# Layernorm-ReLU two-branch graph convolution, three linear layers, merge, and residual

A Trainium2 kernel in raw Bass, and a series of changes to it. Each change is traced through the code, then its result is given.

The kernel works on eight groups of 512 output rows, each aggregated over eight adjacency tiles that pass through a four-slot ring. The scalar, vector and gpsimd engines split adjacency, features, weights and activations into high and low float32r parts. The tensor engine sums three of the four cross products into the PSUM banks `acc`, `layer_ps` and `merge_ps`. Group 0 is aggregated while the features are prepared and layernormed; each later trip aggregates group g while the layers, merge and residual of group g - 1 are interleaved between its tiles. All cross-engine order comes from counting semaphores: `tile_used` and `adj_lo_done` free ring slots, `acc_done`, `act_full_done`, `act_lo_done` and `layer_done` chain the layers, and `merge_done` and `y_done` chain the output.

## The reference

~~~python
import numpy as np
import jax
import jax.numpy as jnp
def _softmax(x, axis=-1):
    return jax.nn.softmax(x, axis=axis)
def _gelu(x):
    return jax.nn.gelu(x, approximate=True)
def _silu(x):
    return jax.nn.silu(x)
def _sigmoid(x):
    return jax.nn.sigmoid(x)
def _layernorm(x, axis=-1, eps=1e-05):
    m = jnp.mean(x, axis=axis, keepdims=True)
    v = jnp.var(x, axis=axis, keepdims=True)
    return (x - m) / jnp.sqrt(v + eps)
def _scatter_add(tgt, idx, src, axis=0):
    return tgt.at[idx].add(src)
def _segment_sum(src, seg, n):
    return jax.ops.segment_sum(src, seg, n)
kernel_name = 'mk_adj_preln_d1_adj_r2_4c57ce'
def setup_inputs(seed: int=0):
    np.random.seed(seed)
    _w = jnp.asarray
    def _rec_inputs():
        import jax
        import jax.numpy as jnp
        _gk = jax.random.key(seed)
        x = -0.0005207 + 1.001 * jax.random.normal(jax.random.fold_in(_gk, 1), (4096, 128), jnp.float32)
        _a = jax.random.bernoulli(jax.random.fold_in(_gk, 2), 0.00390625, (4096, 4096))
        _a = jnp.logical_or(_a, jnp.eye(4096, dtype=bool))
        _af = _a.astype(jnp.float32)
        _af = _af * jax.random.uniform(jax.random.fold_in(_gk, 3), (4096, 4096), jnp.float32, 0.05, 1)
        adj = _af
        return (x, adj)
    x, adj = _rec_inputs()
    def _L0_gnn_setup():
        import jax, jax.numpy as jnp
        import numpy as np
        N = 4096
        D = 128
        L = 3
        def _cxin_conv(x, a, eps, W, b):
            ax = a @ x
            h = ax + (1.0 + eps[0]) * ax
            for i in range(L):
                h = jax.nn.relu(h @ W[i].T + b[i])
            return h
        key = jax.random.key(seed)
        ks = jax.random.split(key, 8)
        s = 1.0 / np.sqrt(D)
        return {'x1': jax.random.normal(ks[0], (N, D), jnp.float32), 'x2': jax.random.normal(ks[1], (N, D), jnp.float32), 'G1': jax.random.uniform(ks[2], (N, N), jnp.float32), 'G2': jax.random.uniform(ks[3], (N, N), jnp.float32), 'eps1': jnp.zeros((1,), jnp.float32), 'eps2': jnp.zeros((1,), jnp.float32), 'W1': jax.random.normal(ks[4], (L, D, D), jnp.float32) * s, 'b1': jnp.zeros((L, D), jnp.float32), 'W2': jax.random.normal(ks[5], (L, D, D), jnp.float32) * s, 'b2': jnp.zeros((L, D), jnp.float32), 'Wm': jax.random.normal(ks[6], (D, 2 * D), jnp.float32) * (1.0 / np.sqrt(2 * D)), 'bm': jnp.zeros((D,), jnp.float32)}
    _L0_gnn_all = _L0_gnn_setup()
    _L0_gnn_in = {k: v for k, v in _L0_gnn_all.items() if k in ('x2', 'eps1', 'eps2', 'W1', 'b1', 'W2', 'b2', 'Wm', 'bm')}
    del _L0_gnn_all
    return {'x': x, 'adj': adj, 'L0_gnn_x2': _L0_gnn_in['x2'], 'L0_gnn_eps1': _L0_gnn_in['eps1'], 'L0_gnn_eps2': _L0_gnn_in['eps2'], 'L0_gnn_W1': _L0_gnn_in['W1'], 'L0_gnn_b1': _L0_gnn_in['b1'], 'L0_gnn_W2': _L0_gnn_in['W2'], 'L0_gnn_b2': _L0_gnn_in['b2'], 'L0_gnn_Wm': _L0_gnn_in['Wm'], 'L0_gnn_bm': _L0_gnn_in['bm']}
def reference(x, adj, L0_gnn_x2, L0_gnn_eps1, L0_gnn_eps2, L0_gnn_W1, L0_gnn_b1, L0_gnn_W2, L0_gnn_b2, L0_gnn_Wm, L0_gnn_bm):
    import jax
    import jax.numpy as jnp
    def _L0_gnn_ref(x1, x2, G1, G2, eps1, eps2, W1, b1, W2, b2, Wm, bm):
        import jax, jax.numpy as jnp
        import numpy as np
        N = 4096
        D = 128
        L = 3
        def _cxin_conv(x, a, eps, W, b):
            ax = a @ x
            h = ax + (1.0 + eps[0]) * ax
            for i in range(L):
                h = jax.nn.relu(h @ W[i].T + b[i])
            return h
        out1 = _cxin_conv(x1, G1, eps1, W1, b1)
        out2 = _cxin_conv(x2, G2, eps2, W2, b2)
        merged = jnp.concatenate((out1, out2), axis=1)
        return merged @ Wm.T + bm
    h = jnp.maximum(_layernorm(x, axis=-1), 0.0)
    x = x + _L0_gnn_ref(h, L0_gnn_x2, adj, adj, L0_gnn_eps1, L0_gnn_eps2, L0_gnn_W1, L0_gnn_b1, L0_gnn_W2, L0_gnn_b2, L0_gnn_Wm, L0_gnn_bm)
    return x
_drawn_inputs = setup_inputs
def setup_inputs(seed=0):
    import zlib
    import numpy as np
    out = dict(_drawn_inputs(seed))
    spreads = {'L0_gnn_b1': (0.0, 0.301), 'L0_gnn_b2': (0.0, 0.302), 'L0_gnn_bm': (0.0, 0.1)}
    factors = {}
    for name, (base, spread) in spreads.items():
        noise = np.random.default_rng([zlib.crc32(name.encode()), seed]).standard_normal(out[name].shape)
        drawn = base * np.exp(spread * noise) if base else spread * noise
        out[name] = jnp.asarray(drawn.astype(out[name].dtype))
    for name, factor in factors.items():
        out[name] = (out[name] * factor).astype(out[name].dtype)
    return out
~~~

## The kernel

This version passes the check below.

~~~python
from contextlib import ExitStack
import concourse.bass as bass
from concourse import mybir
F32 = mybir.dt.float32
F32R = mybir.dt.float32r
ALU = mybir.AluOpType
ACT = mybir.ActivationFunctionType
P = 128
ROWS = 512
KB_TILE = 4
RING = 4
STAGE = 2
LAYERS = 3
LN_EPS = 1e-5
X2, H = 0, 1
def gnn_kernel(nc, adj_tiles, x, x2, x_t, weights_t, biases, eps, out_t):
    GROUPS, TILES = adj_tiles.shape[0], adj_tiles.shape[1]
    KBS = TILES * KB_TILE
    TILE_COLS = KB_TILE * ROWS
    CHUNK = KB_TILE * P
    MATS = 2 * LAYERS + 2
    EVACS = 2 * (LAYERS + 1)
    assert x.shape == (P, KBS * P) and GROUPS * ROWS == x_t.shape[1] and TILES % RING == 0
    with ExitStack() as ctx:
        def sb(name, shape, dt=F32):
            return ctx.enter_context(nc.sbuf_tensor(name, shape, dt))
        def bank(name):
            return ctx.enter_context(nc.psum_tensor(name, [P, ROWS], F32))
        def sem(name):
            return ctx.enter_context(nc.semaphore(name))
        adj_raw = sb("adj_raw", [P, RING, TILE_COLS])
        adj_hi = sb("adj_hi", [P, RING, TILE_COLS], F32R)
        adj_lo = sb("adj_lo", [P, RING, TILE_COLS], F32R)
        feat_hi = sb("feat_hi", [P, 2, KBS * P], F32R)
        feat_lo = sb("feat_lo", [P, 2, KBS * P], F32R)
        x2_raw = sb("x2_raw", [P, STAGE, CHUNK])
        x_raw = sb("x_raw", [P, STAGE, CHUNK])
        x_norm = sb("x_norm", [P, CHUNK])
        stats = sb("stats", [P, KB_TILE, 6])
        mean_var = sb("mean_var", [P, KB_TILE, 2])
        variance = sb("variance", [P, KB_TILE])
        root = sb("root", [P, KB_TILE])
        root_inv = sb("root_inv", [P, KB_TILE])
        half_quot = sb("half_quot", [P, KB_TILE])
        std = sb("std", [P, KB_TILE])
        rstd = sb("rstd", [P, KB_TILE])
        w_raw = sb("w_raw", [P, MATS * P])
        w_hi = sb("w_hi", [P, MATS * P], F32R)
        w_lo = sb("w_lo", [P, MATS * P], F32R)
        bias = sb("bias", [P, 2 * LAYERS + 1])
        eps_sb = sb("eps_sb", [P, 2])
        agg_scale = sb("agg_scale", [P, 2])
        act_hi = sb("act_hi", [P, 2, ROWS], F32R)
        act_lo = sb("act_lo", [P, 2, ROWS], F32R)
        act_full = sb("act_full", [P, 2, ROWS])
        x_res = sb("x_res", [P, ROWS])
        y_sb = sb("y_sb", [P, ROWS])
        acc = [bank("acc_x2"), bank("acc_h")]
        layer_ps = [[bank(f"layer_ps{i}{b}") for b in (X2, H)] for i in range(2)]
        merge_ps = bank("merge_ps")
        adj_landed = [sem(f"adj_landed{s}") for s in range(RING)]
        x2_landed = [sem(f"x2_landed{s}") for s in range(STAGE)]
        x_landed = [sem(f"x_landed{s}") for s in range(STAGE)]
        w_landed = sem("w_landed")
        small_landed = sem("small_landed")
        x_res_landed = sem("x_res_landed")
        adj_hi_done = sem("adj_hi_done")
        adj_lo_done = sem("adj_lo_done")
        tile_used = sem("tile_used")
        x2_hi_done = sem("x2_hi_done")
        x2_lo_done = sem("x2_lo_done")
        h_hi_done = sem("h_hi_done")
        h_lo_done = sem("h_lo_done")
        stats_done = sem("stats_done")
        moments_done = sem("moments_done")
        variance_done = sem("variance_done")
        root_done = sem("root_done")
        std_step = sem("std_step")
        norm_done = sem("norm_done")
        w_hi_done = sem("w_hi_done")
        w_lo_done = sem("w_lo_done")
        scale_part = sem("scale_part")
        scale_done = sem("scale_done")
        acc_done = [sem("acc_x2_done"), sem("acc_h_done")]
        layer_done = sem("layer_done")
        merge_done = sem("merge_done")
        act_hi_done = sem("act_hi_done")
        act_lo_done = sem("act_lo_done")
        act_full_done = sem("act_full_done")
        y_done = sem("y_done")
        stored = sem("stored")
        def mat(w, i):
            return w[:, i * P:(i + 1) * P]
        def layer_mat(i, b):
            return i if b == H else LAYERS + i
        def layer_bias(i, b):
            return bias[:, layer_mat(i, b):layer_mat(i, b) + 1]
        def chunk(feat, b, c):
            return feat[:, b, c * CHUNK:(c + 1) * CHUNK]
        def uses(g, t):
            return g * (TILES // RING) + t // RING + 1
        block = ctx.enter_context(nc.Block())
        @block.sync
        def _(sp):
            def load_tile(g, t, reused):
                if reused:
                    sp.wait_ge(adj_lo_done, g * TILES + (t - RING + 1))
                sp.dma_start(adj_raw[:, t % RING, :], adj_tiles[g, t]).then_inc(adj_landed[t % RING], 16)
            for c in range(TILES):
                if c >= STAGE:
                    sp.wait_ge(x2_hi_done, c - STAGE + 1)
                    sp.wait_ge(x2_lo_done, c - STAGE + 1)
                sp.dma_start(x2_raw[:, c % STAGE, :], x2[:, c * CHUNK:(c + 1) * CHUNK]).then_inc(x2_landed[c % STAGE], 16)
                load_tile(0, c, c >= RING)
                if c >= STAGE:
                    sp.wait_ge(norm_done, c - STAGE + 1)
                sp.dma_start(x_raw[:, c % STAGE, :], x[:, c * CHUNK:(c + 1) * CHUNK]).then_inc(x_landed[c % STAGE], 16)
            with sp.Fori(1, GROUPS) as g:
                for t in range(TILES):
                    load_tile(g, t, True)
        @block.gpsimd
        def _(pool):
            pool.dma_start(eps_sb[:, :], eps.to_broadcast([P, 2])).then_inc(small_landed, 16)
            pool.dma_start(bias[:, :], biases).then_inc(small_landed, 16)
            pool.dma_start(w_raw[:, :], weights_t).then_inc(w_landed, 16)
            for c in range(TILES):
                pool.wait_ge(x2_landed[c % STAGE], 16 * (c // STAGE + 1))
                pool.wait_ge(x2_hi_done, c + 1)
                pool.tensor_tensor(chunk(feat_lo, X2, c), x2_raw[:, c % STAGE, :], chunk(feat_hi, X2, c),
                                   ALU.subtract).then_inc(x2_lo_done, 1)
        @block.scalar
        def _(act):
            def split_tile(g, t, reused):
                act.wait_ge(adj_landed[t % RING], 16 * uses(g, t))
                if reused:
                    act.wait_ge(tile_used, g * TILES + (t - RING + 1))
                act.activation(adj_hi[:, t % RING, :], adj_raw[:, t % RING, :], ACT.Copy).then_inc(adj_hi_done, 1)
            def take_aggregate(g, b):
                act.wait_ge(acc_done[b], g + 1)
                act.activation(act_full[:, b, :], acc[b][:, :], ACT.Copy,
                               scale=agg_scale[:, b:b + 1]).then_inc(act_full_done, 1)
            def take_layer(g, i, b):
                act.wait_ge(layer_done, g * (2 * LAYERS) + (2 * i + b + 1))
                act.activation(act_full[:, b, :], layer_ps[i % 2][b][:, :], ACT.Relu,
                               bias=layer_bias(i, b)).then_inc(act_full_done, 1)
            def rows(g):
                return bass.ds(g * ROWS, ROWS)
            def load_residual(g):
                act.dma_start(x_res[:, :], x_t[:, rows(g)]).then_inc(x_res_landed, 16)
            def store(g):
                act.wait_ge(y_done, g + 1)
                act.dma_start(out_t[:, rows(g)], y_sb[:, :]).then_inc(stored, 16)
            load_residual(0)
            for c in range(TILES):
                act.wait_ge(x2_landed[c % STAGE], 16 * (c // STAGE + 1))
                act.activation(chunk(feat_hi, X2, c), x2_raw[:, c % STAGE, :], ACT.Copy).then_inc(x2_hi_done, 1)
                act.wait_ge(variance_done, c + 1)
                act.activation(root[:, :], variance[:, :], ACT.Sqrt).then_inc(root_done, 1)
                split_tile(0, c, c >= RING)
                act.wait_ge(norm_done, c + 1)
                act.activation(chunk(feat_hi, H, c), x_norm[:, :], ACT.Relu).then_inc(h_hi_done, 1)
                if c == 0:
                    act.wait_ge(small_landed, 32)
                    act.wait_ge(w_landed, 16)
                    act.activation(w_hi[:, :], w_raw[:, :], ACT.Copy).then_inc(w_hi_done, 1)
            act.wait_ge(scale_done, 2)
            with act.Fori(1, GROUPS) as g:
                for t in range(TILES):
                    split_tile(g, t, True)
                    if t == 1:
                        for b in (X2, H):
                            take_aggregate(g - 1, b)
                    if 3 <= t < 3 + LAYERS:
                        for b in (X2, H):
                            take_layer(g - 1, t - 3, b)
                store(g - 1)
                load_residual(g)
            for b in (X2, H):
                take_aggregate(GROUPS - 1, b)
            for i in range(LAYERS):
                for b in (X2, H):
                    take_layer(GROUPS - 1, i, b)
            store(GROUPS - 1)
            act.wait_ge(stored, 16 * GROUPS)
        @block.vector
        def _(dve):
            def split_tile(g, t, reused):
                dve.wait_ge(adj_hi_done, g * TILES + (t + 1))
                if reused:
                    dve.wait_ge(tile_used, g * TILES + (t - RING + 1))
                dve.tensor_tensor(adj_lo[:, t % RING, :], adj_raw[:, t % RING, :], adj_hi[:, t % RING, :],
                                  ALU.subtract).then_inc(adj_lo_done, 1)
            def split_activations(g, i):
                for b in (X2, H):
                    dve.wait_ge(act_full_done, g * EVACS + (2 * i + b + 1))
                    dve.tensor_copy(act_hi[:, b, :], act_full[:, b, :]).then_inc(act_hi_done, 1)
                    dve.wait_ge(act_hi_done, g * EVACS + (2 * i + b + 1))
                    dve.tensor_tensor(act_lo[:, b, :], act_full[:, b, :], act_hi[:, b, :],
                                      ALU.subtract).then_inc(act_lo_done, 1)
            def residual(g, first):
                dve.wait_ge(merge_done, g + 1)
                dve.wait_ge(x_res_landed, 16 * (g + 1))
                if not first:
                    dve.wait_ge(stored, 16 * g)
                dve.scalar_tensor_tensor(out=y_sb[:, :], in0=merge_ps[:, :], scalar=bias[:, 2 * LAYERS:2 * LAYERS + 1],
                                         in1=x_res[:, :], op0=ALU.add, op1=ALU.add).then_inc(y_done, 1)
            dve.wait_ge(small_landed, 32)
            for n, b in enumerate((H, X2)):
                dve.tensor_scalar(agg_scale[:, b:b + 1], eps_sb[:, n:n + 1], 1.0, 1.0, ALU.add,
                                  ALU.add).then_inc(scale_done, 1)
            for c in range(TILES):
                dve.wait_ge(x_landed[c % STAGE], 16 * (c // STAGE + 1))
                xc = x_raw[:, c % STAGE, :]
                for k in range(KB_TILE):
                    dve.bn_stats(stats[:, k, :], xc[:, k * P:(k + 1) * P]).then_inc(stats_done, 1)
                dve.wait_ge(stats_done, KB_TILE * (c + 1))
                for k in range(KB_TILE):
                    dve.bn_aggr(mean_var[:, k, :], stats[:, k, :]).then_inc(moments_done, 1)
                dve.wait_ge(moments_done, KB_TILE * (c + 1))
                dve.tensor_scalar(variance[:, :], mean_var[:, :, 1], LN_EPS, None, ALU.add).then_inc(variance_done, 1)
                split_tile(0, c, c >= RING)
                dve.wait_ge(root_done, c + 1)
                dve.reciprocal(root_inv[:, :], root[:, :]).then_inc(std_step, 1)
                dve.wait_ge(std_step, 4 * c + 1)
                dve.scalar_tensor_tensor(out=half_quot[:, :], in0=variance[:, :], scalar=0.5, in1=root_inv[:, :],
                                         op0=ALU.mult, op1=ALU.mult).then_inc(std_step, 1)
                dve.wait_ge(std_step, 4 * c + 2)
                dve.scalar_tensor_tensor(out=std[:, :], in0=root[:, :], scalar=0.5, in1=half_quot[:, :],
                                         op0=ALU.mult, op1=ALU.add).then_inc(std_step, 1)
                dve.wait_ge(std_step, 4 * c + 3)
                dve.reciprocal(rstd[:, :], std[:, :]).then_inc(std_step, 1)
                dve.wait_ge(std_step, 4 * c + 4)
                for k in range(KB_TILE):
                    last = dve.tensor_scalar(x_norm[:, k * P:(k + 1) * P], xc[:, k * P:(k + 1) * P], mean_var[:, k, 0:1],
                                             rstd[:, k:k + 1], ALU.subtract, ALU.mult)
                last.then_inc(norm_done, 1)
                dve.wait_ge(norm_done, c + 1)
                dve.wait_ge(h_hi_done, c + 1)
                dve.scalar_tensor_tensor(out=chunk(feat_lo, H, c), in0=x_norm[:, :], scalar=0.0, in1=chunk(feat_hi, H, c),
                                         op0=ALU.max, op1=ALU.subtract).then_inc(h_lo_done, 1)
                if c == 0:
                    dve.wait_ge(w_landed, 16)
                    dve.wait_ge(w_hi_done, 1)
                    dve.tensor_tensor(w_lo[:, :], w_raw[:, :], w_hi[:, :], ALU.subtract).then_inc(w_lo_done, 1)
            with dve.Fori(1, GROUPS) as g:
                for t in range(TILES):
                    split_tile(g, t, True)
                    if t == 1:
                        split_activations(g - 1, 0)
                    if 3 <= t < 3 + LAYERS:
                        split_activations(g - 1, t - 2)
                    if t == 3 + LAYERS:
                        residual(g - 1, False)
            for i in range(LAYERS + 1):
                split_activations(GROUPS - 1, i)
            residual(GROUPS - 1, False)
        @block.tensor
        def _(pe):
            def aggregate(g, t, prologue):
                pe.wait_ge(adj_hi_done, g * TILES + (t + 1))
                for b in (X2, H):
                    if prologue:
                        pe.wait_ge((x2_hi_done, h_hi_done)[b], t + 1)
                        pe.wait_ge((x2_lo_done, h_lo_done)[b], t + 1)
                    elif t == 0:
                        pe.wait_ge(act_full_done, (g - 1) * EVACS + (b + 1))
                    for lo_tile in (False, True):
                        if lo_tile and b == X2:
                            pe.wait_ge(adj_lo_done, g * TILES + (t + 1))
                        for k in range(KB_TILE):
                            rows = (adj_lo if lo_tile else adj_hi)[:, t % RING, k * ROWS:(k + 1) * ROWS]
                            kb = t * KB_TILE + k
                            for feat in (feat_hi,) if lo_tile else (feat_hi, feat_lo):
                                mm = pe.matmul(acc[b][:, :], feat[:, b, kb * P:(kb + 1) * P], rows,
                                               start=(kb == 0 and not lo_tile and feat is feat_hi),
                                               stop=(kb == KBS - 1 and lo_tile))
                    if t == TILES - 1:
                        mm.then_inc(acc_done[b], 1)
                    if b == H and t < TILES - 1:
                        mm.then_inc(tile_used, 1)
                if t == TILES - 1:
                    pe.wait_ge(acc_done[H], g + 1)
                    pe.nop().then_inc(tile_used, 1)
            def product(out, terms):
                parts = [(mat(w, i), a[:, b, :]) for w, a in ((w_hi, act_hi), (w_lo, act_hi), (w_hi, act_lo))
                         for i, b in terms]
                for n, (w, a) in enumerate(parts):
                    mm = pe.matmul(out[:, :], w, a, start=(n == 0), stop=(n == len(parts) - 1))
                return mm
            def layer(g, i):
                for b in (X2, H):
                    pe.wait_ge(act_lo_done, g * EVACS + (2 * i + b + 1))
                    product(layer_ps[i % 2][b], [(layer_mat(i, b), b)]).then_inc(layer_done, 1)
            def merge(g, first):
                pe.wait_ge(act_lo_done, g * EVACS + EVACS)
                if not first:
                    pe.wait_ge(y_done, g)
                product(merge_ps, [(2 * LAYERS + 1, X2), (2 * LAYERS, H)]).then_inc(merge_done, 1)
            for t in range(TILES):
                aggregate(0, t, True)
            pe.wait_ge(w_hi_done, 1)
            pe.wait_ge(w_lo_done, 1)
            with pe.Fori(1, GROUPS) as g:
                for t in range(TILES):
                    aggregate(g, t, False)
                    if 1 <= t < 1 + LAYERS:
                        layer(g - 1, t - 1)
                    if t == 1 + LAYERS:
                        merge(g - 1, False)
            for i in range(LAYERS):
                layer(GROUPS - 1, i)
            merge(GROUPS - 1, False)
def kernel(x, adj, L0_gnn_x2, L0_gnn_eps1, L0_gnn_eps2, L0_gnn_W1, L0_gnn_b1, L0_gnn_W2, L0_gnn_b2, L0_gnn_Wm,
           L0_gnn_bm):
    import numpy as np
    import concourse.bacc as bacc
    from concourse.bass_utils import run_bass_kernel_spmd
    x, adj, x2 = np.asarray(x), np.asarray(adj), np.asarray(L0_gnn_x2)
    n, d = x.shape
    groups, tiles = n // ROWS, n // (P * KB_TILE)
    adj_tiles = np.ascontiguousarray(
        adj.reshape(groups, ROWS, P, tiles, KB_TILE).transpose(0, 3, 2, 4, 1)).reshape(groups, tiles, P, KB_TILE * ROWS)
    w1, w2, wm = np.asarray(L0_gnn_W1), np.asarray(L0_gnn_W2), np.asarray(L0_gnn_Wm)
    weights_t = np.concatenate([w.T for w in w1] + [w.T for w in w2] + [wm[:, :d].T, wm[:, d:].T], axis=1)
    biases = np.concatenate([np.asarray(L0_gnn_b1).T, np.asarray(L0_gnn_b2).T, np.asarray(L0_gnn_bm)[:, None]], axis=1)
    eps = np.concatenate([np.asarray(L0_gnn_eps1), np.asarray(L0_gnn_eps2)])[None, :]
    arrays = {
        "adj_tiles": adj_tiles,
        "x": np.ascontiguousarray(x).reshape(P, -1),
        "x2": np.ascontiguousarray(x2).reshape(P, -1),
        "x_t": np.ascontiguousarray(x.T),
        "weights_t": np.ascontiguousarray(weights_t),
        "biases": np.ascontiguousarray(biases),
        "eps": np.ascontiguousarray(eps),
    }
    nc = bacc.Bacc("TRN2", target_bir_lowering=False, num_devices=1)
    args = [nc.dram_tensor(name, a.shape, mybir.dt.from_np(a.dtype), kind="ExternalInput").ap()
            for name, a in arrays.items()]
    args.append(nc.dram_tensor("y_t", (d, n), F32, kind="ExternalOutput").ap())
    gnn_kernel(nc, *args)
    r = run_bass_kernel_spmd(nc, [arrays], core_ids=[0])
    return np.ascontiguousarray(r.results[0]["y_t"].T)
~~~

## The check

Each version is built for the chip and then run in the instruction-level simulator with its race detector on. The run must end, and the outputs must be finite and agree with the reference within bounds. A version can fail by a data race (a PSUM bank conflict among them), a semaphore race, a deadlock, NaN or inf, wrong values, a read of memory that it has not written, or a refusal by the build. The simulator fills memory that was never written with NaN and refuses most reads of bytes that still belong to an earlier tile.

## Change 1, to the kernel above

~~~diff
--- before.py
+++ after.py
@@ -263,7 +263,7 @@
                         pe.wait_ge((x2_hi_done, h_hi_done)[b], t + 1)
                         pe.wait_ge((x2_lo_done, h_lo_done)[b], t + 1)
                     elif t == 0:
-                        pe.wait_ge(act_full_done, (g - 1) * EVACS + (b + 1))
+                        pe.wait_ge(act_lo_done, (g - 1) * EVACS + (b + 1))
                     for lo_tile in (False, True):
                         if lo_tile and b == X2:
                             pe.wait_ge(adj_lo_done, g * TILES + (t + 1))
@@ -282,8 +282,8 @@
                     pe.wait_ge(acc_done[H], g + 1)
                     pe.nop().then_inc(tile_used, 1)
             def product(out, terms):
-                parts = [(mat(w, i), a[:, b, :]) for w, a in ((w_hi, act_hi), (w_lo, act_hi), (w_hi, act_lo))
-                         for i, b in terms]
+                parts = [(mat(w, i), a[:, b, :]) for i, b in terms
+                         for w, a in ((w_hi, act_hi), (w_lo, act_hi), (w_hi, act_lo))]
                 for n, (w, a) in enumerate(parts):
                     mm = pe.matmul(out[:, :], w, a, start=(n == 0), stop=(n == len(parts) - 1))
                 return mm
~~~

At t == 0 `aggregate` now waits on `act_lo_done` instead of `act_full_done`, and `product` lists its matmuls term by term rather than operand pair by operand pair. Two things are to be checked: whether the awaited `act_lo_done` count is reachable before `aggregate(g, 0)` and implies `acc[b]` has been read, and whether `merge_ps` still receives every part in one accumulation group.

`EVACS` is 8, so `split_activations(g - 1, 0)` brings `act_lo_done` to `(g - 1) * 8 + 1` for X2 and one more for H. It stands at t == 1 of vector body g, behind two `split_tile` calls whose `tile_used` waits are 8g - 3 and 8g - 2. Group g - 1 alone brings that count to 8g. The scalar engine passes the same two waits, and `take_aggregate(g - 1, b)` then needs `acc_done[b]` at g, raised by `aggregate(g - 1, 7)`. Nothing here needs `aggregate(g, 0)`, so the count is reachable. Each subtract that raises it stands behind `dve.wait_ge(act_full_done, ...)` for the same count, raised by the activation that reads `acc[b]`. The Trainium skill's PSUM page makes both queues strict FIFO, so the count implies the read.

`merge` passes two terms, giving six parts. `start` is true only at n == 0 and `stop` only at n == 5, so the same six products add into `merge_ps` in another order. `act_lo_done` at `g * EVACS + EVACS` precedes all six. A one-term `layer` call keeps its list unchanged.

Verdict: it passes the check.

Result: the version passed the check.

## Change 2, to the kernel above

~~~diff
--- before.py
+++ after.py
@@ -63,7 +63,6 @@
         x_landed = [sem(f"x_landed{s}") for s in range(STAGE)]
         w_landed = sem("w_landed")
         small_landed = sem("small_landed")
-        x_res_landed = sem("x_res_landed")
         adj_hi_done = sem("adj_hi_done")
         adj_lo_done = sem("adj_lo_done")
         tile_used = sem("tile_used")
@@ -88,7 +87,7 @@
         act_lo_done = sem("act_lo_done")
         act_full_done = sem("act_full_done")
         y_done = sem("y_done")
-        stored = sem("stored")
+        res_in_y_out = sem("res_in_y_out")
         def mat(w, i):
             return w[:, i * P:(i + 1) * P]
         def layer_mat(i, b):
@@ -146,10 +145,10 @@
             def rows(g):
                 return bass.ds(g * ROWS, ROWS)
             def load_residual(g):
-                act.dma_start(x_res[:, :], x_t[:, rows(g)]).then_inc(x_res_landed, 16)
+                act.dma_start(x_res[:, :], x_t[:, rows(g)]).then_inc(res_in_y_out, 16)
             def store(g):
                 act.wait_ge(y_done, g + 1)
-                act.dma_start(out_t[:, rows(g)], y_sb[:, :]).then_inc(stored, 16)
+                act.dma_start(out_t[:, rows(g)], y_sb[:, :]).then_inc(res_in_y_out, 16)
             load_residual(0)
             for c in range(TILES):
                 act.wait_ge(x2_landed[c % STAGE], 16 * (c // STAGE + 1))
@@ -181,7 +180,7 @@
                 for b in (X2, H):
                     take_layer(GROUPS - 1, i, b)
             store(GROUPS - 1)
-            act.wait_ge(stored, 16 * GROUPS)
+            act.wait_ge(res_in_y_out, 16 * 2 * GROUPS)
         @block.vector
         def _(dve):
             def split_tile(g, t, reused):
@@ -197,11 +196,9 @@
                     dve.wait_ge(act_hi_done, g * EVACS + (2 * i + b + 1))
                     dve.tensor_tensor(act_lo[:, b, :], act_full[:, b, :], act_hi[:, b, :],
                                       ALU.subtract).then_inc(act_lo_done, 1)
-            def residual(g, first):
+            def residual(g):
                 dve.wait_ge(merge_done, g + 1)
-                dve.wait_ge(x_res_landed, 16 * (g + 1))
-                if not first:
-                    dve.wait_ge(stored, 16 * g)
+                dve.wait_ge(res_in_y_out, 16 * (2 * g + 1))
                 dve.scalar_tensor_tensor(out=y_sb[:, :], in0=merge_ps[:, :], scalar=bias[:, 2 * LAYERS:2 * LAYERS + 1],
                                          in1=x_res[:, :], op0=ALU.add, op1=ALU.add).then_inc(y_done, 1)
             dve.wait_ge(small_landed, 32)
@@ -250,10 +247,10 @@
                     if 3 <= t < 3 + LAYERS:
                         split_activations(g - 1, t - 2)
                     if t == 3 + LAYERS:
-                        residual(g - 1, False)
+                        residual(g - 1)
             for i in range(LAYERS + 1):
                 split_activations(GROUPS - 1, i)
-            residual(GROUPS - 1, False)
+            residual(GROUPS - 1)
         @block.tensor
         def _(pe):
             def aggregate(g, t, prologue):
@@ -291,10 +288,8 @@
                 for b in (X2, H):
                     pe.wait_ge(act_lo_done, g * EVACS + (2 * i + b + 1))
                     product(layer_ps[i % 2][b], [(layer_mat(i, b), b)]).then_inc(layer_done, 1)
-            def merge(g, first):
+            def merge(g):
                 pe.wait_ge(act_lo_done, g * EVACS + EVACS)
-                if not first:
-                    pe.wait_ge(y_done, g)
                 product(merge_ps, [(2 * LAYERS + 1, X2), (2 * LAYERS, H)]).then_inc(merge_done, 1)
             for t in range(TILES):
                 aggregate(0, t, True)
@@ -306,10 +301,10 @@
                     if 1 <= t < 1 + LAYERS:
                         layer(g - 1, t - 1)
                     if t == 1 + LAYERS:
-                        merge(g - 1, False)
+                        merge(g - 1)
             for i in range(LAYERS):
                 layer(GROUPS - 1, i)
-            merge(GROUPS - 1, False)
+            merge(GROUPS - 1)
 def kernel(x, adj, L0_gnn_x2, L0_gnn_eps1, L0_gnn_eps2, L0_gnn_W1, L0_gnn_b1, L0_gnn_W2, L0_gnn_b2, L0_gnn_Wm,
            L0_gnn_bm):
     import numpy as np
~~~

The residual loads and output stores now share one semaphore, `res_in_y_out`, and `merge` no longer waits on `y_done`. Two things are to be checked: whether `16 * (2 * g + 1)` is reached only when the load into `x_res` and every earlier store from `y_sb` have landed, and whether `merge(g)` writes `merge_ps` only after `residual(g - 1)` has read it.

The scalar engine issues `load_residual(0)`, then `store(g - 1)` and `load_residual(g)` per trip, then the last store; each DMA adds 16. `store(g)` waits for `y_done` at g + 1, which `residual(g)` itself raises, and load g + 1 stands behind that store. So while `residual(g)` waits, only loads 0 to g and stores 0 to g - 1 can have been issued: 2g + 1 DMAs, at most `16 * (2 * g + 1)`. The threshold equals that maximum, so it needs all 16 from each. Load g overwrites `x_res` only behind `y_done` at g, after `residual(g - 1)` has read it. The closing wait is 256, eight loads plus eight stores.

`merge(g)` waits for `act_lo_done` at 8g + 8. Those last eight increments follow `act_full_done` counts above 8g, which begin with `take_aggregate(g, b)`. On the scalar engine that call comes after `store(g - 1)`, which, before `load_residual(g)` ends body g, runs `act.wait_ge(y_done, g + 1)` with g - 1, hence count g. `y_done` at g means `residual(g - 1)` has finished reading `merge_ps`, so the write follows the read.

Verdict: it passes the check.

Result: the version passed the check.

## Change 3, on top of change 2

~~~diff
--- before.py
+++ after.py
@@ -162,7 +162,6 @@
                     act.wait_ge(small_landed, 32)
                     act.wait_ge(w_landed, 16)
                     act.activation(w_hi[:, :], w_raw[:, :], ACT.Copy).then_inc(w_hi_done, 1)
-            act.wait_ge(scale_done, 2)
             with act.Fori(1, GROUPS) as g:
                 for t in range(TILES):
                     split_tile(g, t, True)
~~~

The scalar engine's wait on `scale_done` ahead of its group loop is removed, while the vector engine still increments that semaphore. Two things are to be checked: whether both columns of `agg_scale` are ordered before `take_aggregate` by the scalar engine's remaining waits on vector work, and whether `scale_done` may be incremented with no wait on it left in the kernel.

The vector engine writes the two columns of `agg_scale` in its first two `tensor_scalar` instructions, after `dve.wait_ge(small_landed, 32)`, and never writes them again. Behind them, chunk 0 runs four `bn_stats`, a wait for `stats_done` at 4, four `bn_aggr`, a wait for `moments_done` at 4, and the add that raises `variance_done`. The scalar engine passes `act.wait_ge(variance_done, c + 1)` and `act.wait_ge(norm_done, c + 1)` for all eight chunks before its group loop. Its first read of `agg_scale` is `take_aggregate(0, b)` at t == 1 of trip 1. The Trainium skill's PSUM page says that the VectorE queue is strict FIFO and that an engine-attached increment fires on completion. `variance_done` at 1 therefore puts both columns in place, seven chunks before that read.

`.then_inc(scale_done, 1)` runs twice, once per column, and leaves the semaphore at 2. An increment holds up no engine; a semaphore's count holds an engine at a `wait_ge` line, and no engine now compares this count. The semaphore is used for nothing else, so its value cannot satisfy another wait early.

Verdict: it passes the check.

Result: the version passed the check.

## Change 4, on top of change 2

~~~diff
--- before.py
+++ after.py
@@ -260,7 +260,7 @@
                         pe.wait_ge((x2_hi_done, h_hi_done)[b], t + 1)
                         pe.wait_ge((x2_lo_done, h_lo_done)[b], t + 1)
                     elif t == 0:
-                        pe.wait_ge(act_full_done, (g - 1) * EVACS + (b + 1))
+                        pe.wait_ge(act_lo_done, (g - 1) * EVACS + (b + 1))
                     for lo_tile in (False, True):
                         if lo_tile and b == X2:
                             pe.wait_ge(adj_lo_done, g * TILES + (t + 1))
~~~

At t == 0 `aggregate` now waits on `act_lo_done`, from the vector engine, where it waited on `act_full_done`, from the scalar engine. Two things are to be checked: whether the count `(g - 1) * EVACS + (b + 1)` implies that `take_aggregate` has read `acc[b]`, and whether `split_activations(g - 1, 0)` can finish without any signal from `aggregate(g, 0)`.

For `i` = 0, the vector engine's subtract in `split_activations(g - 1, 0)` raises `act_lo_done` to `(g - 1) * 8 + 1` for X2 and to `+ 2` for H. Before it, on the same engine, stands `dve.wait_ge(act_full_done, g * EVACS + (2 * i + b + 1))`, which with g - 1 is the same number. That `act_full_done` count is raised by the activation in `take_aggregate(g - 1, b)`, the only reader of `acc[b]`, and the scalar queue is strict FIFO. The new wait therefore contains the old one, and `acc[b]` has been read.

`split_activations(g - 1, 0)` runs at t == 1 of vector body g. The `split_tile` calls ahead of it, on both engines, wait for `tile_used` at 8g - 3 and 8g - 2, and the loads for t 0 and 1 wait for `adj_lo_done` at the same numbers. Group g - 1 takes both counts to 8g. `take_aggregate` then needs `acc_done[b]` at g, from `aggregate(g - 1, 7)`. No signal of `aggregate(g, 0)` is among these, so the tensor engine's wait is always met.

Verdict: it passes the check.

Result: the version passed the check.

## Change 5, to the kernel above

~~~diff
--- before.py
+++ after.py
@@ -128,6 +128,20 @@
                 pool.wait_ge(x2_hi_done, c + 1)
                 pool.tensor_tensor(chunk(feat_lo, X2, c), x2_raw[:, c % STAGE, :], chunk(feat_hi, X2, c),
                                    ALU.subtract).then_inc(x2_lo_done, 1)
+            def rows(g):
+                return bass.ds(g * ROWS, ROWS)
+            def load_residual(g):
+                pool.dma_start(x_res[:, :], x_t[:, rows(g)]).then_inc(x_res_landed, 16)
+            def store(g):
+                pool.wait_ge(y_done, g + 1)
+                pool.nop()
+                pool.dma_start(out_t[:, rows(g)], y_sb[:, :]).then_inc(stored, 16)
+            load_residual(0)
+            store(0)
+            with pool.Fori(1, GROUPS) as g:
+                load_residual(g)
+                store(g)
+            pool.wait_ge(stored, 16 * GROUPS)
         @block.scalar
         def _(act):
             def split_tile(g, t, reused):
@@ -135,22 +149,18 @@
                 if reused:
                     act.wait_ge(tile_used, g * TILES + (t - RING + 1))
                 act.activation(adj_hi[:, t % RING, :], adj_raw[:, t % RING, :], ACT.Copy).then_inc(adj_hi_done, 1)
-            def take_aggregate(g, b):
+            def split_aggregate(g, b, first):
                 act.wait_ge(acc_done[b], g + 1)
-                act.activation(act_full[:, b, :], acc[b][:, :], ACT.Copy,
-                               scale=agg_scale[:, b:b + 1]).then_inc(act_full_done, 1)
-            def take_layer(g, i, b):
+                if first:
+                    act.wait_ge(scale_done, 1)
+                else:
+                    act.wait_ge(merge_done, g)
+                act.activation(act_hi[:, b, :], acc[b][:, :], ACT.Copy,
+                               scale=agg_scale[:, b:b + 1]).then_inc(act_hi_done, 1)
+            def split_layer(g, i, b):
                 act.wait_ge(layer_done, g * (2 * LAYERS) + (2 * i + b + 1))
-                act.activation(act_full[:, b, :], layer_ps[i % 2][b][:, :], ACT.Relu,
-                               bias=layer_bias(i, b)).then_inc(act_full_done, 1)
-            def rows(g):
-                return bass.ds(g * ROWS, ROWS)
-            def load_residual(g):
-                act.dma_start(x_res[:, :], x_t[:, rows(g)]).then_inc(x_res_landed, 16)
-            def store(g):
-                act.wait_ge(y_done, g + 1)
-                act.dma_start(out_t[:, rows(g)], y_sb[:, :]).then_inc(stored, 16)
-            load_residual(0)
+                act.activation(act_hi[:, b, :], layer_ps[i % 2][b][:, :], ACT.Relu,
+                               bias=layer_bias(i, b)).then_inc(act_hi_done, 1)
             for c in range(TILES):
                 act.wait_ge(x2_landed[c % STAGE], 16 * (c // STAGE + 1))
                 act.activation(chunk(feat_hi, X2, c), x2_raw[:, c % STAGE, :], ACT.Copy).then_inc(x2_hi_done, 1)
@@ -163,25 +173,20 @@
                     act.wait_ge(small_landed, 32)
                     act.wait_ge(w_landed, 16)
                     act.activation(w_hi[:, :], w_raw[:, :], ACT.Copy).then_inc(w_hi_done, 1)
-            act.wait_ge(scale_done, 2)
             with act.Fori(1, GROUPS) as g:
                 for t in range(TILES):
                     split_tile(g, t, True)
                     if t == 1:
                         for b in (X2, H):
-                            take_aggregate(g - 1, b)
+                            split_aggregate(g - 1, b, False)
                     if 3 <= t < 3 + LAYERS:
                         for b in (X2, H):
-                            take_layer(g - 1, t - 3, b)
-                store(g - 1)
-                load_residual(g)
+                            split_layer(g - 1, t - 3, b)
             for b in (X2, H):
-                take_aggregate(GROUPS - 1, b)
+                split_aggregate(GROUPS - 1, b, False)
             for i in range(LAYERS):
                 for b in (X2, H):
-                    take_layer(GROUPS - 1, i, b)
-            store(GROUPS - 1)
-            act.wait_ge(stored, 16 * GROUPS)
+                    split_layer(GROUPS - 1, i, b)
         @block.vector
         def _(dve):
             def split_tile(g, t, reused):
@@ -190,11 +195,18 @@
                     dve.wait_ge(tile_used, g * TILES + (t - RING + 1))
                 dve.tensor_tensor(adj_lo[:, t % RING, :], adj_raw[:, t % RING, :], adj_hi[:, t % RING, :],
                                   ALU.subtract).then_inc(adj_lo_done, 1)
-            def split_activations(g, i):
-                for b in (X2, H):
-                    dve.wait_ge(act_full_done, g * EVACS + (2 * i + b + 1))
-                    dve.tensor_copy(act_hi[:, b, :], act_full[:, b, :]).then_inc(act_hi_done, 1)
-                    dve.wait_ge(act_hi_done, g * EVACS + (2 * i + b + 1))
+            def split_aggregate(g, b):
+                dve.wait_ge(act_hi_done, g * EVACS + (b + 1))
+                dve.scalar_tensor_tensor(out=act_lo[:, b, :], in0=acc[b][:, :], scalar=agg_scale[:, b:b + 1],
+                                         in1=act_hi[:, b, :], op0=ALU.mult, op1=ALU.subtract).then_inc(act_lo_done, 1)
+            def split_layer(g, i):
+                for b in (X2, H):
+                    dve.wait_ge(layer_done, g * (2 * LAYERS) + (2 * i + b + 1))
+                    dve.tensor_scalar(act_full[:, b, :], layer_ps[i % 2][b][:, :], layer_bias(i, b), 0.0,
+                                      ALU.add, ALU.max).then_inc(act_full_done, 1)
+                for b in (X2, H):
+                    dve.wait_ge(act_full_done, g * (2 * LAYERS) + (2 * i + b + 1))
+                    dve.wait_ge(act_hi_done, g * EVACS + (2 * (i + 1) + b + 1))
                     dve.tensor_tensor(act_lo[:, b, :], act_full[:, b, :], act_hi[:, b, :],
                                       ALU.subtract).then_inc(act_lo_done, 1)
             def residual(g, first):
@@ -246,13 +258,16 @@
                 for t in range(TILES):
                     split_tile(g, t, True)
                     if t == 1:
-                        split_activations(g - 1, 0)
+                        for b in (X2, H):
+                            split_aggregate(g - 1, b)
                     if 3 <= t < 3 + LAYERS:
-                        split_activations(g - 1, t - 2)
+                        split_layer(g - 1, t - 3)
                     if t == 3 + LAYERS:
                         residual(g - 1, False)
-            for i in range(LAYERS + 1):
-                split_activations(GROUPS - 1, i)
+            for b in (X2, H):
+                split_aggregate(GROUPS - 1, b)
+            for i in range(LAYERS):
+                split_layer(GROUPS - 1, i)
             residual(GROUPS - 1, False)
         @block.tensor
         def _(pe):
~~~

Residual loads and stores move to gpsimd, the scalar engine writes `act_hi` directly from PSUM, and the vector engine computes `act_lo`, filling `act_full` only for layers. Two things are to be checked: whether the `act_full_done` count awaited in `aggregate` at t == 0 is reachable there and shows `acc[b]` free, and whether `act_hi` is overwritten only after all its readers finish.

In `aggregate(1, 0)` the unchanged line `pe.wait_ge(act_full_done, (g - 1) * EVACS + (b + 1))` asks for count 1 before the X2 matmuls. The scalar engine's evacuations now raise `act_hi_done`; only the vector engine's `split_layer` raises `act_full_done`. Its first call is `split_layer(0, 0)` at t == 3 of body 1, behind `layer_done` at 1. `layer_done` is raised only by `layer`, and `layer(0, 0)` stands at t == 1 of tensor body 1, behind `aggregate(1, 0)`. So the tensor engine waits for `act_full_done` to leave 0, while the vector engine, and the scalar engine in its own `split_layer(0, 0, X2)`, wait for `layer_done` to leave 0. On gpsimd, `store(0)` waits for `y_done` at 1.

`act_hi` itself is guarded: its writers wait for `merge_done` or for the `layer_done` of the product that read it, and that product had waited for `act_lo_done`. A second fault lies beyond: both engines read one `layer_ps` bank on the same `layer_done` count, unordered, and two such reads at once are what the Trainium skill's PSUM page calls a collision. With `layer_done` at 0 it is never met; the circle stops everything first.

Verdict: it deadlocks.

Result: the version deadlocked.

~~~text
DeadlockException: Deadlock detected!
simulate(): machine quiescent with 31 timeline(s) still parked — deadlock:
  core 0 I-1086: parked on DeviceAcquire { device: Engine { engine: PE, component: WAIT_STAGE }, role: OTHER, parts: DeviceParts { mask: 65535, mode: 0 } }
  core 0 I-1086: parked on SemWait { wait: SyncWait { sync_type: semaphore, id: 134, ant_name: Some("act_full_done"), wait_mode: sem_ge_reg, wait_value: None, wait_reg: Some("PE_tmp_1083") }, receive_overhead_ns: 29 }
  core 0 I-1087: parked on DeviceAcquire { device: Engine { engine: PE, component: WAIT_STAGE }, role: OTHER, parts: DeviceParts { mask: 65535, mode: 0 } }
  core 0 I-1088: parked on DeviceAcquire { device: Engine { engine: PE, component: WAIT_STAGE }, role: OTHER, parts: DeviceParts { mask: 65535, mode: 0 } }
[cut]
~~~
